# A change to a kernel

A Trainium2 kernel in raw Bass. Each change is traced through the code before it is run; then its result is given, and at the end why.

## The inputs

From the reference program:

~~~python
kernel_name = 'mk_conv_preact_d2_conv_nchw128_r4_cb332c'
~~~

The reference program's inputs, by name, type and shape:

~~~text
x: float32 [1, 32, 56, 56]
L0_conv_b_rel_table: float32 [169, 4]
L0_conv_b_qkv_w: float32 [96, 32]
L0_conv_b_proj_w: float32 [32, 32]
L0_conv_b_proj_b: float32 [32]
L0_conv_b_ln_g: float32 [32]
L0_conv_b_ln_b: float32 [32]
L0_conv_b_fc1_w: float32 [128, 32]
L0_conv_b_fc1_b: float32 [128]
L0_conv_b_fc2_w: float32 [32, 128]
L0_conv_b_fc2_b: float32 [32]
L0_conv_g_rel_table: float32 [3969, 4]
L0_conv_g_qkv_w: float32 [96, 32]
L0_conv_g_proj_w: float32 [32, 32]
L0_conv_g_proj_b: float32 [32]
L0_conv_g_ln_g: float32 [32]
L0_conv_g_ln_b: float32 [32]
L0_conv_g_fc1_w: float32 [128, 32]
L0_conv_g_fc1_b: float32 [128]
L0_conv_g_fc2_w: float32 [32, 128]
L0_conv_g_fc2_b: float32 [32]
L1_conv_W_enc: float32 [32, 256]
L1_conv_b_enc: float32 [256]
L1_conv_log_dt: float32 [256]
L1_conv_A_log_real: float32 [256, 4]
L1_conv_A_imag: float32 [256, 4]
L1_conv_C_real: float32 [256, 4]
L1_conv_C_imag: float32 [256, 4]
L1_conv_D: float32 [256]
L1_conv_W_glu: float32 [256, 512]
L1_conv_b_glu: float32 [512]
L1_conv_ln_gamma: float32 [256]
L1_conv_ln_beta: float32 [256]
L1_conv_W_dec: float32 [256, 32]
L1_conv_b_dec: float32 [32]
~~~

## The kernel

This version passes the check below. Parts that the changes do not touch are left out, as marked.

~~~python
from contextlib import ExitStack
import numpy as np
import concourse.bass as bass
from concourse import mybir
ALU = mybir.AluOpType
ACT = mybir.ActivationFunctionType
AX = mybir.AxisListType
F32 = mybir.dt.float32
F16 = mybir.dt.float16
C = 32
IMG = 56
PX = IMG * IMG
HEADS, HD = 4, 8
# ... lines 14 to 17 left out
CW = 448
# ... lines 19 to 21 left out
ZH = C + 1
ZC = 2 * ZH + 1
SIDE = {"b": 7, "g": 8}
# ... lines 25 to 27 left out
    at, where = 0, {}
# ... lines 29 to 41 left out
def vit_s4d_kernel(nc, x, x_win, consts, pick, stage_b, stage_g, s4d, w_glu, tab_b, tab_g, out):
    with ExitStack() as ctx:
        def sb(name, shape, dt=F32):
            return ctx.enter_context(nc.sbuf_tensor(name, shape, dt))
        def sem(name):
            return ctx.enter_context(nc.semaphore(name))
        ps = ctx.enter_context(nc.psum_tensor("ps", [128, 8, 512], F32))
        cst = sb("cst", [128, CONST_W])
        sel = sb("sel", [128, 128], F16)
# ... lines 51 to 56 left out
        ust = {k: sb("ust_" + k, [96, PX + 16], F16) for k in "bgs"}
# ... lines 58 to 61 left out
        bt = {k: sb("bt_" + k, [128, HEADS, 2, 64], F16) for k in "bg"}
# ... lines 63 to 66 left out
        vm = vm_buf[:, 0:2048].rearrange("p (b w h c) -> p b w h c", b=2, w=8, h=HEADS)
        fill = sb("fill", [128, 512], F16)
        mx = sb("mx", [128, 2, HEADS * 8])
        mxt = sb("mxt", [128, 2, 32])
        mxe = sb("mxe", [128, 2, 16, 32], F16)
        head_of = sb("head_of", [128, HEADS])
        col_of = sb("col_of", [128, 8])
        quad_of = sb("quad_of", [128, 4])
        half_of = sb("half_of", [128, 2])
# ... lines 76 to 82 stand in the diff
        rec = sb("rec", [128, 2, 256])
        on = sb("on", [128, 2, 448])
# ... lines 85 to 89 left out
        yn = sb("yn", [128, 448])
        wpr = {k: sb("wpr_" + k, [32, HEADS, 4, HD]) for k in "bg"}
        wpx = {k: sb("wpx_" + k, [128, 2, 32]) for k in "bg"}
        pbc = {k: sb("pbc_" + k, [128, 1]) for k in "bg"}
        im = {k: sb("im_" + k, [128, 96]) for k in "bg"}
        aff = {k: sb("aff_" + k, [128, 96]) for k in "bg"}
        cvec = {k: sb("cvec_" + k, [96, 1]) for k in "bg"}
        center16 = sb("center16", [64, 32], F16)
        x1 = sb("x1", [96, PX])
        stats = sb("stats", [96, 2, NCH, 6])
# ... lines 100 to 117 left out
        PAD = TAPS
# ... lines 119 to 133 left out
        wdg = sb("wdg", [128, 2, 32])
        wdc = sb("wdc", [128, 2, ZH])
        wdc_hl = sb("wdc_hl", [128, 2, 2 * ZH], F16)
        zs = sb("zs", [TT, 2, TPC, ZH])
        dcst = sb("dcst", [32, 1])
# ... lines 139 to 147 left out
        s_bt = {k: sem("bias_split_" + k) for k in "bg"}
        s_prep = sem("weights_prepared_dve")
        s_ws = {k: sem("qkv_split_" + k) for k in "bg"}
        s_fold = {k: sem("fold_mm_" + k) for k in "bg"}
        s_folded = {k: sem("folded_" + k) for k in "bg"}
        s_gn = sem("group_norm_dve")
        s_uhi = {k: sem("u_hi_" + k) for k in "bgs"}
        s_ulo = {k: sem("u_lo_" + k) for k in "bgs"}
# ... lines 156 to 158 left out
        s_qks = {k: sem("qk_split_" + k) for k in "bg"}
# ... lines 160 to 162 left out
        s_mx = {k: sem("row_max_" + k) for k in "bg"}
        s_mxt = {k: sem("row_max_turned_" + k) for k in "bg"}
        s_mxe = {k: sem("row_max_spread_" + k) for k in "bg"}
        s_p2 = {k: sem("turned_scores_mm_" + k) for k in "bg"}
        s_exp = {k: sem("exp_" + k) for k in "bg"}
        s_pv = {k: sem("pv_mm_" + k) for k in "bg"}
        s_ln = {k: sem("row_sum_log_" + k) for k in "bg"}
        s_rec = {k: sem("row_inverse_" + k) for k in "bg"}
        s_wpr = sem("proj_spread")
        s_const = sem("attention_constants")
        s_rstd = {k: sem("ln_rstd_" + k) for k in "bg"}
        s_img = {k: sem("image_order_" + k) for k in "bg"}
        s_on = {k: sem("attention_out_" + k) for k in "bg"}
        s_pj = {k: sem("proj_mm_" + k) for k in "bg"}
        s_sq = {k: sem("ln_square_" + k) for k in "bg"}
        s_var = {k: sem("ln_var_mm_" + k) for k in "bg"}
        s_lnv = {k: sem("ln_var_log_" + k) for k in "bg"}
        s_yn = {k: sem("ln_out_" + k) for k in "bg"}
        s_ff = {k: sem("ff_mm_" + k) for k in "bg"}
# ... lines 182 to 203 left out
        s_gws = sem("tap_weights_split")
# ... lines 205 to 238 left out
        def const(name, rows=128):
            a, w = CONST_AT[name]
            return cst[0:rows, a:a + w]
        def weight(k, name, rows=128, first=0):
            a, w = STAGE_AT[name]
            return par[k][first:rows, a:a + w]
        def s4(name, rows=128):
            a, w = S4D_AT[name]
            return p1[0:rows, a:a + w]
        def geometry(k):
# ... lines 249 to 272 stand in the diff
            return ps[:, 4 + ring[k][use] % 2, :]
# ... lines 274 to 465 left out
            def dec_weights():
                for a in range(2):
                    ins = nc.gpsimd.tensor_scalar(wdg[:, a, :], s4("wdec")[:, a * C:(a + 1) * C],
                                                  s4("gamma")[:, a:a + 1], None, ALU.mult)
                ins.then_inc(s_wd, 1)
# ... lines 471 to 525 left out
        def _(act):
# ... lines 527 to 539 left out
            def window_hi(n):
                c = slice(n * 784, (n + 1) * 784)
                nc.scalar.activation(ust["b"][:, c], x1[:, c], ACT.Identity, bias=gr[:, 0, 1:2],
                                     scale=gr[:, 0, 0:1]).then_inc(s_uhi["b"], 1)
            def window_f32(n):
                c = slice(n * 784, (n + 1) * 784)
                nc.scalar.activation(u32[32:64, c], x1[32:64, c], ACT.Identity, bias=gr[32:64, 0, 1:2],
                                     scale=gr[32:64, 0, 0:1]).then_inc(s_u32b, 1)
            def qk_hi(k, i):
                cw = geometry(k)[3]
                act.wait_ge(s_qk[k], i + 1)
                if i >= 4:
                    act.wait_ge(s_qks[k], i - 3)
                nc.scalar.copy(q_hi[:, i % 4, 0:cw], qk_bank(k, i)[:, 0:cw]).then_inc(s_qkhi[k], 1)
            def value_out(k, g):
# ... lines 555 to 605 stand in the diff
                                     bias=eps[rows, :]).then_inc(s_lnv[k], 1)
                act.wait_ge(s_lnv[k], g + 1)
# ... lines 608 to 614 stand in the diff
                for r in rows_of("b", g):
                    act.wait_ge(s_ff["b"], r + 1)
                    if r == 0:
                        act.wait_ge(s_ulop["b"], 2)
                    nc.scalar.activation(u32[:, r * cw:(r + 1) * cw], ring_bank("b", ("f", r))[0:96, 0:cw],
                                         ACT.Identity, bias=cvec["b"][:, :]).then_inc(s_ffo, 1)
            def grid_hi(r):
                act.wait_ge(s_img["b"], 5)
                src = x1[:, r * CW:(r + 1) * CW].rearrange("p (y j x) -> p j y x", y=8, x=8)
                dst = ust["g"][:, r * CW:(r + 1) * CW].rearrange("p (j y x) -> p j y x", y=8, x=8)
                nc.scalar.copy(dst, src).then_inc(s_uhi["g"], 1)
            for k in "bg":
# ... lines 627 to 636 left out
                else:
# ... lines 638 to 643 left out
                    for i in range(4, 8):
# ... lines 645 to 651 stand in the diff
                    if g >= 1:
                        ln_square(k, g - 1)
# ... lines 654 to 664 left out
                        window_f32(3)
# ... lines 666 to 688 stand in the diff
                nc.scalar.activation(ust["s"][:, c], x1[:, c], ACT.Identity, bias=gr[:, 1, 1:2],
                                     scale=gr[:, 1, 0:1]).then_inc(s_uhi["s"], 1)
                if n == 0:
                    act.wait_ge(s_padz, 1)
                    for s in range(2):
                        rows = slice(32 * s, 32 * s + 32)
# ... lines 695 to 725 left out
        def _(dve):
# ... lines 727 to 760 left out
            def fold(k):
                dve.wait_ge(s_fold[k], 1)
                for w2 in range(2):
                    nc.vector.tensor_scalar(wpx[k][:, w2, :], ps[:, 0, 0:32], head_of[:, w2:w2 + 1], None, ALU.mult)
                nc.vector.tensor_copy(pbc[k][:, :], ps[:, 0, 32:33])
                nc.vector.tensor_tensor(im[k][:, :], ps[:, 0, 64:160], const("ident_rep"),
                                        ALU.add).then_inc(s_folded[k], 1)
                dve.wait_ge(s_folded[k], 1)
                nc.vector.tensor_scalar(aff[k][:, :], im[k][:, :], weight(k, "ln_g"), None,
                                        ALU.mult).then_inc(s_folded[k], 1)
            def fold_constant(k):
                dve.wait_ge(s_fold[k], 2)
                nc.vector.tensor_tensor(cvec[k][:, :], ps[0:96, 0, 256:257], weight(k, "fc2_b", 96),
                                        ALU.add).then_inc(s_folded[k], 1)
            def split_lo(k, c, n):
# ... lines 776 to 778 left out
                else:
                    nc.vector.tensor_scalar(u32[32:64, c], x1[32:64, c], gr[32:64, j, 0:1], gr[32:64, j, 1:2],
                                            ALU.mult, ALU.add).then_inc(s_u32, 1)
# ... lines 782 to 798 left out
            def attention_constants():
# ... lines 800 to 806 left out
                ins.then_inc(s_const, 1)
            def attention_tiles():
                dve.wait_ge(s_const, 2)
                nc.vector.tensor_tensor(half_of[:, :], quad_of[:, 0:2], quad_of[:, 2:4], ALU.add)
# ... lines 811 to 819 stand in the diff
                                               in1=half_of[:, :].unsqueeze(1).broadcast_to([128, 8, 2]),
# ... lines 821 to 864 stand in the diff
                                               in1=rstd[rows, 0:cw], op0=ALU.add, op1=ALU.mult).then_inc(s_yn[k], 1)
            def residual(r):
                cw = geometry("g")[3]
                c = slice(r * cw, (r + 1) * cw)
                dve.wait_ge(s_ff["g"], r + 1)
                dve.wait_ge(s_xr, 48)
                nc.vector.scalar_tensor_tensor(out=u32[:, c], in0=ring_bank("g", ("f", r))[0:96, 0:cw],
                                               scalar=cvec["g"][:, :], in1=xr[:, c], op0=ALU.add,
                                               op1=ALU.add).then_inc(s_x1, 1)
# ... lines 874 to 877 left out
            def block_to_image(first, last):
# ... lines 879 to 887 stand in the diff
                    dve.wait_ge(s_ulop["g"], 4)
                to_image("g", 14 * r, 14 * (r + 1))
                dve.wait_ge(s_img["g"], r + 1)
                ins = nc.vector.bn_stats(stats[:, 1, r, :], x1[:, :].rearrange("p (c k) -> p c k", c=C)
                                         [:, :, 14 * r:14 * (r + 1)])
                if r == NCH - 1:
                    ins.then_inc(s_gn, 1)
# ... lines 895 to 905 left out
            def tap_sums():
# ... lines 907 to 914 left out
                for a in range(2):
                    nc.vector.tensor_scalar(edge[:, a, :], cum[:, a, :], cum[:, a, TAPS - 1:TAPS],
                                            s4("benc")[:, a:a + 1], ALU.subtract, ALU.mult)
# ... lines 918 to 934 stand in the diff
                dve.wait_ge(s_wdc, 2)
                nc.vector.tensor_tensor(wdc_hl[:, :, ZH:2 * ZH], wdc[:, :, :], wdc_hl[:, :, 0:ZH],
                                        ALU.subtract).then_inc(s_wdc, 1)
# ... lines 938 to 947 left out
            for k in "bg":
# ... lines 949 to 969 left out
                    qk_split(k, i)
# ... lines 971 to 989 stand in the diff
                    if k == "b":
# ... lines 991 to 1015 stand in the diff
                split_lo("s", slice(n * CW, (n + 1) * CW), n)
# ... lines 1017 to 1091 left out
        def _(pe):
            def fold(k):
                pe.wait_ge(s_cst, 16)
                pe.wait_ge(s_pb if k == "b" else s_pg, 16)
                bank = ps[:, 0, :]
                pe.wait_ge(s_wpr, 1 + "bg".index(k))
                nc.tensor.matmul(bank[:, 0:32], wpr[k][:, :, :, :].rearrange("p h r d -> p (h r d)"),
                                 const("center", 32)[:, 0:32], start=True, stop=True)
                nc.tensor.matmul(bank[:, 32:33], const("center", 32), weight(k, "proj_b", 32),
                                 start=True, stop=True)
                nc.tensor.matmul(bank[:, 64:160], weight(k, "fc1"), weight(k, "fc2t"), start=True,
                                 stop=True).then_inc(s_fold[k], 1)
            def fold_constant(k):
                pe.wait_ge(s_folded[k], 1)
                bank = ps[:, 0, :]
                nc.tensor.matmul(bank[0:96, 256:257], weight(k, "fc2t"), weight(k, "fc1_b"), start=True, stop=False)
                nc.tensor.matmul(bank[0:96, 256:257], im[k][0:32, :], weight(k, "ln_b", 32), start=False,
                                 stop=True).then_inc(s_fold[k], 1)
            def qk(k, i):
                cw = geometry(k)[3]
                r, a = i // 2, i % 2
                if i >= 8 and i % 4 < 2:
                    pe.wait_ge(s_mx[k], min(i // 2, 8))
                elif i >= 8:
                    pe.wait_ge(s_qks[k], i - 1)
                elif i >= 4:
                    pe.wait_ge(s_qks[k], i - 3)
# ... lines 1119 to 1127 stand in the diff
                    else:
                        pe.wait_ge(*(s_ulo["g"], r + 1) if r < 3 else (s_ulop["g"], r - 2))
                nc.tensor.matmul(qk_bank(k, i)[:, 0:cw], wst[k][:, a * 128:(a + 1) * 128],
                                 ust[k][:, r * cw:(r + 1) * cw], start=True, stop=True).then_inc(s_qk[k], 1)
            def values(k, g):
# ... lines 1133 to 1141 stand in the diff
            def scores(k, g, hp):
                s, T, n, cw = geometry(k)
                u = 2 * g + hp
                if u:
                    pe.wait_ge(s_mx[k], u)
                else:
# ... lines 1148 to 1168 stand in the diff
                ins.then_inc(s_p1[k], 1)
            def turned_scores(k, g, hp):
                s, T, n, cw = geometry(k)
                u = 2 * g + hp
# ... lines 1173 to 1213 stand in the diff
                if u:
# ... lines 1215 to 1264 stand in the diff
            def tap_weights():
                pe.wait_ge(s_gt, 2)
                for a in range(2):
                    for j in range(4):
                        ins = nc.tensor.transpose(ps[:, a, j * 128:(j + 1) * 128],
                                                  gt[:, a, j * 128:(j + 1) * 128], const("ident"))
                    ins.then_inc(s_gtm, 1)
# ... lines 1272 to 1281 stand in the diff
            fold("b")
            fold_constant("b")
            for k in "bg":
# ... lines 1285 to 1292 left out
                scores(k, 0, 1)
# ... lines 1294 to 1310 stand in the diff
                            qk(k, i)
# ... lines 1312 to 1337 stand in the diff
            keep_running(24)
            pe.wait_ge(s_first, 1)
            for n in range(NCH):
# ... lines 1341 to 1343 left out
                for a in range(2):
# ... lines 1345 to 1348 left out
                    for wt, ut in ((gw_hi, u4hi), (gw_lo, u4hi), (gw_hi, u4lo)):
# ... lines 1350 to 1353 left out
                        for j in range(4):
                            at = PAD + n * CW - 4 * j
# ... lines 1356 to 1358 left out
                    ins.then_inc(s_cv, 1)
# ... lines 1360 to 1367 stand in the diff
                m = 0
# ... lines 1369 to 1377 left out
                    ins = nc.tensor.matmul(squares(n)[:, q:q + 1], rsq[n % 2][a][:, tok], const("mean256")[:, 0:1],
                                           start=(n < last or (a == 0 and q == 0)), stop=(n < last or a == 1),
                                           skip_group_check=True)
# ... lines 1381 to 1446 left out
def _stack(parts, rows=128):
    total = sum(a.shape[1] for a in parts)
    whole = np.zeros((rows, total), np.float32)
    at = 0
# ... lines 1451 to 1458 left out
    rows = np.arange(128)
# ... lines 1460 to 1512 left out
~~~

## The check

Each version is built for the chip and then run in the instruction-level simulator with its race detector on. The run must end, and the outputs must be finite and agree with the reference within bounds. A version can fail by a data race, a semaphore race, a deadlock, NaN or inf, wrong values, a read of memory that it has not written, or a refusal by the build. The simulator fills memory that was never written with NaN and refuses most reads of bytes that still belong to an earlier tile.

## Change 1, to the kernel above

~~~diff
--- before.py
+++ after.py
@@ -76,7 +76,7 @@
         key_of = sb("key_of", [128, 2, 2])
         mask = sb("mask", [128, 16])
         negsel = sb("negsel", [128, HEADS, 64], F16)
-        ones = sb("ones", [128, 3, 32])
+        ones = sb("ones", [128, 2, 32])
         pr = sb("pr", [128, 3, 2048])
         pt = sb("pt", [128, 2, 2048])
         den = sb("den", [128, 256])
@@ -249,24 +249,38 @@
             s = SIDE[k]
             n = IMG // s
             return s, s * s, n, s * IMG
+        strips = {"b": [[(0, 0, 8), (1, 0, 8)], [(2, 0, 8), (3, 0, 8)], [(4, 0, 8), (5, 0, 8)],
+                        [(6, 0, 4), (6, 4, 4)], [(7, 0, 4), (7, 4, 4)]],
+                  "g": [[(0, 0, 7), (1, 0, 7)], [(2, 0, 7), (3, 0, 7)], [(4, 0, 7), (5, 0, 7)],
+                        [(6, 0, 4), (6, 4, 3)]]}
+        groups = {k: len(strips[k]) for k in "bg"}
         def rows_of(k, g):
-            n = IMG // SIDE[k]
-            return [r for r in (2 * g, 2 * g + 1) if r < n]
+            return sorted({r for r, _, _ in strips[k][g]})
+        def wide(k, g):
+            return strips[k][g][0][2]
+        def group_of(k, r):
+            return next(g for g in range(groups[k]) if r in rows_of(k, g))
         def ln_rows(k, g):
             first = 64 * (g % 2)
-            return slice(first, first + 32 * len(rows_of(k, g)))
-        def halves_of(k):
-            n = IMG // SIDE[k]
-            return ((0, 4), (4, n))
+            return slice(first, first + 64)
+        def halves_of(k, g):
+            return ((0, 4), (4, wide(k, g))) if wide(k, g) > 4 else ((0, wide(k, g)),)
+        def halves_done(k, g):
+            return sum(len(halves_of(k, i)) for i in range(g + 1))
+        def half_index(k, g, half):
+            return halves_done(k, g - 1) + half
+        def tiles_for(k, g):
+            return 2 * rows_of(k, g)[-1] + 2
+        def rows_done(k, g):
+            return rows_of(k, g)[-1] + 1
         def ring_uses(k):
-            n = IMG // SIDE[k]
             uses = [("v", 0)]
-            for g in range(4):
+            for g in range(groups[k]):
                 if g >= 1:
                     uses += [("n", g - 1)] + [("f", r) for r in rows_of(k, g - 1)]
-                if g < 3:
+                if g < groups[k] - 1:
                     uses.append(("v", g + 1))
-            uses += [("n", 3)] + [("f", r) for r in rows_of(k, 3)]
+            uses += [("n", groups[k] - 1)] + [("f", r) for r in rows_of(k, groups[k] - 1)]
             return uses
         ring = {k: {u: i for i, u in enumerate(ring_uses(k))} for k in "bg"}
         def ring_bank(k, use):
@@ -555,51 +569,50 @@
                 s, T, n, cw = geometry(k)
                 act.wait_ge(s_v[k], g + 1)
                 if g >= 2:
-                    act.wait_ge(s_pv[k], 2 * g - 2)
+                    act.wait_ge(s_pv[k], halves_done(k, g - 2))
                 elif k == "g":
-                    act.wait_ge(s_pv["b"], 8)
+                    act.wait_ge(s_pv["b"], halves_done("b", groups["b"] - 1))
                 else:
                     act.wait_ge(s_vmz, 1)
-                for w2 in range(len(rows_of(k, g))):
+                for w2, (r, j0, nj) in enumerate(strips[k][g]):
                     rows = slice(64 * w2, 64 * w2 + T)
-                    src = ring_bank(k, ("v", g))[rows, 0:n * C].rearrange("p (w h d) -> p w h d", h=HEADS, d=HD)
-                    ins = nc.scalar.copy(vm[rows, g % 2, 0:n, :, HD * w2:HD * w2 + HD], src)
+                    src = ring_bank(k, ("v", g))[rows, 0:nj * C].rearrange("p (w h d) -> p w h d", h=HEADS, d=HD)
+                    ins = nc.scalar.copy(vm[rows, g % 2, 0:nj, :, HD * w2:HD * w2 + HD], src)
                 ins.then_inc(s_vm[k], 1)
             def exp(k, g, hp):
-                cw = geometry(k)[3]
-                np_ = 64 * len(rows_of(k, g))
+                cw = wide(k, g) * geometry(k)[1]
                 act.wait_ge(s_p2[k], 2 * g + hp + 1)
                 if g >= 3:
-                    act.wait_ge(s_pv[k], 2 * g - 4)
+                    act.wait_ge(s_pv[k], halves_done(k, g - 3))
                 elif k == "g":
-                    act.wait_ge(s_pv["b"], 8)
-                dst = pr[0:np_, g % 3, 1024 * hp:1024 * hp + 1024].rearrange("p (h c) -> p h c", h=2)
-                nc.scalar.activation(dst[:, :, 0:cw], ps[0:np_, 2:4, 0:cw], ACT.Exp).then_inc(s_exp[k], 1)
+                    act.wait_ge(s_pv["b"], halves_done("b", groups["b"] - 1))
+                dst = pr[:, g % 3, 1024 * hp:1024 * hp + 1024].rearrange("p (h c) -> p h c", h=2)
+                nc.scalar.activation(dst[:, :, 0:cw], ps[:, 2:4, 0:cw], ACT.Exp).then_inc(s_exp[k], 1)
             def row_inverse(k, g, half):
                 T = geometry(k)[1]
-                first, last = halves_of(k)[half]
+                first, last = halves_of(k, g)[half]
                 w = (last - first) * T
-                u = 2 * g + half
+                u = half_index(k, g, half)
                 act.wait_ge(s_pv[k], u + 1)
                 if u >= 2:
                     act.wait_ge(s_on[k], u - 1)
                 elif k == "g":
-                    act.wait_ge(s_on["b"], 8)
+                    act.wait_ge(s_on["b"], halves_done("b", groups["b"] - 1))
                 nc.scalar.activation(den[:, 0:w], ps[:, 6, 256:256 + w], ACT.Ln).then_inc(s_ln[k], 1)
                 act.wait_ge(s_ln[k], u + 1)
-                nc.scalar.activation(rec[:, half, 0:w], den[:, 0:w], ACT.Exp, scale=-1.0).then_inc(s_rec[k], 1)
+                nc.scalar.activation(rec[:, u % 2, 0:w], den[:, 0:w], ACT.Exp, scale=-1.0).then_inc(s_rec[k], 1)
             def ln_square(k, g):
-                cw = geometry(k)[3]
+                cw = wide(k, g) * geometry(k)[1]
                 rows = ln_rows(k, g)
                 act.wait_ge(s_pj[k], g + 1)
                 if g >= 2:
                     act.wait_ge(s_var[k], g - 1)
                 elif k == "g":
-                    act.wait_ge(s_var["b"], 4)
+                    act.wait_ge(s_var["b"], groups["b"])
                 nc.scalar.activation(sq[rows, 0:cw], ps[rows, 7, 0:cw], ACT.Square,
                                      bias=pbc[k][rows, :]).then_inc(s_sq[k], 1)
             def ln_rstd(k, g):
-                cw = geometry(k)[3]
+                cw = wide(k, g) * geometry(k)[1]
                 rows = ln_rows(k, g)
                 act.wait_ge(s_var[k], g + 1)
                 nc.scalar.activation(lnv[rows, 0:cw], ring_bank(k, ("n", g))[rows, 0:cw], ACT.Ln,
@@ -608,7 +621,7 @@
                 if g >= 2:
                     act.wait_ge(s_yn[k], g - 1)
                 elif k == "g":
-                    act.wait_ge(s_yn["b"], 4)
+                    act.wait_ge(s_yn["b"], groups["b"])
                 nc.scalar.activation(rstd[rows, 0:cw], lnv[rows, 0:cw], ACT.Exp, scale=-0.5).then_inc(s_rstd[k], 1)
             def block_out(g):
                 cw = geometry("b")[3]
@@ -645,7 +658,8 @@
                         qk_hi("g", i)
                 value_out(k, 0)
                 act.wait_ge(s_eps, 1)
-                for g in range(4):
+                last = groups[k] - 1
+                for g in range(groups[k]):
                     exp(k, g, 0)
                     if k == "b" and g == 0:
                         window_f32(2)
@@ -666,23 +680,24 @@
                     for i in (8 + 4 * g, 9 + 4 * g):
                         if i < 2 * n:
                             qk_hi(k, i)
-                    row_inverse(k, g, 1)
+                    if len(halves_of(k, g)) > 1:
+                        row_inverse(k, g, 1)
                     if k == "b" and g >= 1:
                         block_out(g - 1)
                     for i in (10 + 4 * g, 11 + 4 * g):
                         if i < 2 * n:
                             qk_hi(k, i)
-                    if g < 3:
+                    if g < last:
                         value_out(k, g + 1)
-                    if k == "g" and g == 3:
+                    if k == "g" and g == last - 1:
                         for a in range(2):
                             act.wait_ge(s_gtm, a + 1)
                             nc.scalar.copy(gw_hi[:, :, a * 128:(a + 1) * 128],
                                            ps[:, a, :].rearrange("p (j d) -> p j d", j=4)).then_inc(s_gwc, 1)
-                ln_square(k, 3)
-                ln_rstd(k, 3)
+                ln_square(k, last)
+                ln_rstd(k, last)
                 if k == "b":
-                    block_out(3)
+                    block_out(last)
             act.wait_ge(s_gn, 8)
             for n in range(NCH):
                 c = slice(n * CW, (n + 1) * CW)
@@ -811,9 +826,9 @@
                 nc.vector.tensor_scalar(negsel[:, :, :], head_of[:, :].unsqueeze(2).broadcast_to([128, HEADS, 64]),
                                         -8.0, None, ALU.mult)
                 for i in range(2):
-                    nc.vector.tensor_copy(ones[:, i, :].rearrange("p (r w d) -> p r w d", r=2, w=2),
-                                          key_of[:, i, :].unsqueeze(1).unsqueeze(3).broadcast_to([128, 2, 2, 8]))
-                nc.vector.tensor_copy(ones[:, 2, :], key_of[:, 1, 0:1].broadcast_to([128, 32])).then_inc(s_const, 1)
+                    ins = nc.vector.tensor_copy(ones[:, i, :].rearrange("p (r w d) -> p r w d", r=2, w=2),
+                                              key_of[:, i, :].unsqueeze(1).unsqueeze(3).broadcast_to([128, 2, 2, 8]))
+                ins.then_inc(s_const, 1)
                 dve.wait_ge(s_const, 3)
                 nc.vector.scalar_tensor_tensor(out=mask[:, :].rearrange("p (j a) -> p j a", a=2),
                                                in0=col_of[:, :].unsqueeze(2).broadcast_to([128, 8, 2]), scalar=0.125,
@@ -821,44 +836,44 @@
                                                op0=ALU.mult, op1=ALU.mult).then_inc(s_const, 1)
                 dve.wait_ge(s_const, 4)
             def row_max(k, g, hp):
-                s, T, n, cw = geometry(k)
-                np_ = 64 * len(rows_of(k, g))
+                T, n = geometry(k)[1], wide(k, g)
                 dve.wait_ge(s_p1[k], 2 * g + hp + 1)
                 if k == "b" and g == 0 and hp == 0:
                     dve.wait_ge(s_mxz, 1)
-                m = mx[0:np_, g % 2, 16 * hp:16 * hp + 16].rearrange("p (h j) -> p h j", h=2)
-                nc.vector.tensor_reduce(m[:, :, 0:n], ps[0:np_, 0:2, 0:cw].rearrange("p h (j m) -> p h j m", m=T),
+                m = mx[:, g % 2, 16 * hp:16 * hp + 16].rearrange("p (h j) -> p h j", h=2)
+                nc.vector.tensor_reduce(m[:, :, 0:n], ps[:, 0:2, 0:n * T].rearrange("p h (j m) -> p h j m", m=T),
                                         AX.X, ALU.max).then_inc(s_mx[k], 1)
             def spread_max(k, g):
-                np_ = 64 * len(rows_of(k, g))
                 dve.wait_ge(s_mx[k], 2 * g + 2)
-                nc.vector.transpose(mxt[0:np_, g % 2, :], mx[0:np_, g % 2, :]).then_inc(s_mxt[k], 1)
+                nc.vector.transpose(mxt[:, g % 2, :], mx[:, g % 2, :]).then_inc(s_mxt[k], 1)
                 dve.wait_ge(s_mxt[k], g + 1)
                 if g >= 2:
                     dve.wait_ge(s_p2[k], 2 * g - 2)
                 elif k == "g":
-                    dve.wait_ge(s_p2["b"], 8)
-                nc.vector.tensor_tensor(mxe[0:np_, g % 2, :, :],
-                                        mxt[0:np_, g % 2, :].unsqueeze(1).broadcast_to([np_, 16, 32]),
-                                        mask[0:np_, :].unsqueeze(2).broadcast_to([np_, 16, 32]),
+                    dve.wait_ge(s_p2["b"], 2 * groups["b"])
+                w = 2 * wide(k, g)
+                nc.vector.tensor_tensor(mxe[:, g % 2, 0:w, :],
+                                        mxt[:, g % 2, :].unsqueeze(1).broadcast_to([128, w, 32]),
+                                        mask[:, 0:w].unsqueeze(2).broadcast_to([128, w, 32]),
                                         ALU.mult).then_inc(s_mxe[k], 1)
             def attention_out(k, g, half):
                 T = geometry(k)[1]
-                first, last = halves_of(k)[half]
+                first, last = halves_of(k, g)[half]
                 w = (last - first) * T
-                dve.wait_ge(s_rec[k], 2 * g + half + 1)
+                u = half_index(k, g, half)
+                dve.wait_ge(s_rec[k], u + 1)
                 if g >= 2:
                     dve.wait_ge(s_pj[k], g - 1)
                 elif k == "g":
-                    dve.wait_ge(s_pj["b"], 4)
-                nc.vector.tensor_tensor(on[:, g % 2, first * T:last * T], ps[:, 6, 0:w], rec[:, half, 0:w],
+                    dve.wait_ge(s_pj["b"], groups["b"])
+                nc.vector.tensor_tensor(on[:, g % 2, first * T:last * T], ps[:, 6, 0:w], rec[:, u % 2, 0:w],
                                         ALU.mult).then_inc(s_on[k], 1)
             def layer_norm(k, g):
-                cw = geometry(k)[3]
+                cw = wide(k, g) * geometry(k)[1]
                 rows = ln_rows(k, g)
                 dve.wait_ge(s_rstd[k], g + 1)
                 if g >= 2:
-                    dve.wait_ge(s_ff[k], 2 * g - 2)
+                    dve.wait_ge(s_ff[k], rows_done(k, g - 2))
                 elif k == "g":
                     dve.wait_ge(s_ff["b"], 8)
                 nc.vector.scalar_tensor_tensor(out=yn[rows, 0:cw], in0=ps[rows, 7, 0:cw], scalar=pbc[k][rows, :],
@@ -879,9 +894,6 @@
                 cw = geometry("b")[3]
                 dve.wait_ge(s_ffo, last)
                 to_image("b", first * cw // C, last * cw // C)
-            def row_to_image(r):
-                residual(r)
-                image_row(r)
             def image_row(r):
                 dve.wait_ge(s_x1, r + 1)
                 if r == 0:
@@ -918,17 +930,18 @@
                     ins = nc.vector.tensor_tensor(ybias[:, a:a + 1], cum[:, a, TAPS - 1:TAPS],
                                                   s4("benc")[:, a:a + 1], ALU.mult)
                 ins.then_inc(s_edge, 1)
-            def s4d_weights():
+            def tap_split():
                 for a in range(2):
                     dve.wait_ge(s_gwc, a + 1)
                     nc.vector.tensor_tensor(gw_lo[:, :, a * 128:(a + 1) * 128],
                                             ps[:, a, :].rearrange("p (j d) -> p j d", j=4),
                                             gw_hi[:, :, a * 128:(a + 1) * 128], ALU.subtract).then_inc(s_gws, 1)
+            def dec_weights():
                 dve.wait_ge(s_wdm, 1)
                 for a in range(2):
-                    nc.vector.tensor_tensor(wdc[:, a, 0:C], wdg[:, a, :], ps[:, 2, 0:C], ALU.subtract)
+                    nc.vector.tensor_tensor(wdc[:, a, 0:C], wdg[:, a, :], ps[:, 0, 0:C], ALU.subtract)
                     nc.vector.tensor_copy(wdc[:, a, C:C + 1], const("mean256")[:, 0:1])
-                nc.vector.tensor_tensor(dcst[:, :], ps[0:32, 2, 64:65], s4("b_dec", 32),
+                nc.vector.tensor_tensor(dcst[:, :], ps[0:32, 0, 64:65], s4("b_dec", 32),
                                         ALU.add).then_inc(s_wdc, 1)
                 dve.wait_ge(s_wdc, 1)
                 nc.vector.tensor_copy(wdc_hl[:, :, 0:ZH], wdc[:, :, :]).then_inc(s_wdc, 1)
@@ -971,19 +984,25 @@
                 if k == "b":
                     dve.wait_ge(s_abs, 1)
                     nc.vector.reciprocal(tk[:, 21, :], tk[:, 19, :]).then_inc(s_tapin, 1)
-                for g in range(4):
-                    if g < 3:
+                last = groups[k] - 1
+                for g in range(groups[k]):
+                    if g < last:
                         row_max(k, g + 1, 0)
                         row_max(k, g + 1, 1)
                     if g >= 1:
                         layer_norm(k, g - 1)
                     attention_out(k, g, 0)
-                    if g < 3:
+                    if g < last:
                         spread_max(k, g + 1)
                     for i in (8 + 4 * g, 9 + 4 * g):
                         if i < 2 * n:
                             qk_split(k, i)
-                    attention_out(k, g, 1)
+                    if k == "g" and g == last:
+                        dec_weights()
+                    if k == "g" and g >= 1:
+                        residual(rows_of("g", g - 1)[0])
+                    if len(halves_of(k, g)) > 1:
+                        attention_out(k, g, 1)
                     for i in (10 + 4 * g, 11 + 4 * g):
                         if i < 2 * n:
                             qk_split(k, i)
@@ -991,25 +1010,27 @@
                         if g == 0:
                             split_bias("g")
                             split_weights("g")
-                        if g == 2:
+                        if g == last - 1:
                             fold("g")
-                        if g == 3:
+                        if g == last:
                             fold_constant("g")
                         if g >= 1:
-                            block_to_image(2 * g - 2, 2 * g)
+                            block_to_image(rows_of("b", g - 1)[0], rows_done("b", g - 1))
                     else:
-                        if g == 2:
+                        if g >= 1:
+                            first, second = rows_of("g", g - 1)
+                            image_row(first)
+                            residual(second)
+                            image_row(second)
+                        if g == 1:
                             tap_sums()
-                        if g == 3:
-                            s4d_weights()
-                        if g >= 1:
-                            for r in rows_of("g", g - 1):
-                                row_to_image(r)
-                layer_norm(k, 3)
+                        if g == last - 1:
+                            tap_split()
+                layer_norm(k, last)
                 if k == "g":
-                    row_to_image(6)
+                    residual(6)
+                    image_row(6)
                 else:
-                    block_to_image(6, 7)
                     block_to_image(7, 8)
             group_norm(1, 5)
             for n in range(NCH):
@@ -1119,9 +1140,9 @@
                 elif i == 0 and k == "g":
                     pe.wait_ge(s_ffo, 8)
                 elif i == 2 and k == "g":
-                    pe.wait_ge(s_on["b"], 8)
+                    pe.wait_ge(s_on["b"], halves_done("b", groups["b"] - 1))
                 elif i == 3 and k == "g":
-                    pe.wait_ge(s_yn["b"], 4)
+                    pe.wait_ge(s_yn["b"], groups["b"])
                 if a == 0:
                     if k == "b":
                         pe.wait_ge(*(s_ulo["b"], r // 2 + 1) if r < 4 else (s_ulop["b"], r // 2 - 1))
@@ -1133,9 +1154,11 @@
                 s, T, n, cw = geometry(k)
                 wait_ring_free(pe, k, ("v", g))
                 bank = ring_bank(k, ("v", g))
-                for j in range(n):
-                    for w2, r in enumerate(rows_of(k, g)):
-                        at = (r * n + j) * T
+                for j in range(wide(k, g)):
+                    for w2, (r, j0, nj) in enumerate(strips[k][g]):
+                        if j >= nj:
+                            continue
+                        at = (r * n + j0 + j) * T
                         ins = nc.tensor.matmul(bank[64 * w2:64 * w2 + T, j * C:(j + 1) * C], ust[k][:, at:at + T],
                                                wst[k][:, 256:288], start=True, stop=True)
                 ins.then_inc(s_v[k], 1)
@@ -1148,21 +1171,23 @@
                     pe.wait_ge(s_folded[k], 3)
                     pe.wait_ge(s_sel, 16)
                     pe.wait_ge(s_bt[k], 2)
-                np_ = 64 * len(rows_of(k, g))
+                nw = wide(k, g)
                 if g >= 2:
                     pe.wait_ge(s_qks[k], min(4 * g + 4, 2 * n))
                 for hh in range(2):
                     h = 2 * hp + hh
-                    nc.tensor.matmul(ps[0:np_, hh, 0:cw].rearrange("p (w m) -> p w m", m=T), sel[:, 0:np_],
-                                     bt[k][:, h, 0:1, 0:T].broadcast_to([128, n, T]), start=True, stop=True)
-                pe.wait_ge(s_qks[k], min(4 * g + 4, 2 * n))
-                for j in range(n):
+                    nc.tensor.matmul(ps[:, hh, 0:nw * T].rearrange("p (w m) -> p w m", m=T), sel[:, :],
+                                     bt[k][:, h, 0:1, 0:T].broadcast_to([128, nw, T]), start=True, stop=True)
+                pe.wait_ge(s_qks[k], tiles_for(k, g))
+                for j in range(nw):
                     for i in range(2):
-                        for w2, r in enumerate(rows_of(k, g)):
+                        for w2, (r, j0, nj) in enumerate(strips[k][g]):
+                            if j >= nj:
+                                continue
                             hh = (i + w2) % 2
                             h = 2 * hp + hh
                             hr = slice(32 * h, 32 * h + 32)
-                            win = slice((r * n + j) * T, (r * n + j + 1) * T)
+                            win = slice((r * n + j0 + j) * T, (r * n + j0 + j + 1) * T)
                             ins = nc.tensor.matmul(ps[64 * w2:64 * w2 + T, hh, j * T:(j + 1) * T],
                                                    qs[hr, win], ks[hr, win],
                                                    start=False, stop=True, skip_group_check=True)
@@ -1173,41 +1198,41 @@
                 if u:
                     pe.wait_ge(s_exp[k], u)
                 elif k == "g":
-                    pe.wait_ge(s_exp["b"], 8)
-                nr = len(rows_of(k, g))
+                    pe.wait_ge(s_exp["b"], 2 * groups["b"])
+                nw = wide(k, g)
                 for hh in range(2):
                     h = 2 * hp + hh
-                    nc.tensor.matmul(ps[0:64 * nr, 2 + hh, 0:cw].rearrange("p (w m) -> p w m", m=T),
-                                     bt[k][:, h, 0:nr, :].rearrange("p w m -> p (w m)"),
-                                     sel[:, 0:T].unsqueeze(1).broadcast_to([128, n, T]), start=True, stop=True)
-                for j in range(n):
+                    nc.tensor.matmul(ps[:, 2 + hh, 0:nw * T].rearrange("p (w m) -> p w m", m=T),
+                                     bt[k][:, h, :, :].rearrange("p w m -> p (w m)"),
+                                     sel[:, 0:T].unsqueeze(1).broadcast_to([128, nw, T]), start=True, stop=True)
+                for j in range(nw):
                     for i in range(2):
-                        for w2, r in enumerate(rows_of(k, g)):
+                        for w2, (r, j0, nj) in enumerate(strips[k][g]):
+                            if j >= nj:
+                                continue
                             hh = (i + w2) % 2
                             h = 2 * hp + hh
                             hr = slice(32 * h, 32 * h + 32)
-                            win = slice((r * n + j) * T, (r * n + j + 1) * T)
+                            win = slice((r * n + j0 + j) * T, (r * n + j0 + j + 1) * T)
                             nc.tensor.matmul(ps[64 * w2:64 * w2 + T, 2 + hh, j * T:(j + 1) * T],
                                              ks[hr, win], qs[hr, win],
                                              start=False, stop=True, skip_group_check=True)
                 pe.wait_ge(s_const, 4)
                 pe.wait_ge(s_mxe[k], g + 1)
                 for i in range(2):
-                    for w2 in range(nr):
+                    for w2 in range(2):
                         hh = (i + w2) % 2
                         rows = slice(64 * w2, 64 * w2 + 64)
-                        m = mxe[rows, g % 2, 0:2 * n, :].rearrange("p (j a) l -> p j (a l)", a=2)
-                        ins = nc.tensor.matmul(ps[64 * w2:64 * w2 + T, 2 + hh, 0:cw].rearrange("p (w m) -> p w m", m=T),
+                        m = mxe[rows, g % 2, 0:2 * nw, :].rearrange("p (j a) l -> p j (a l)", a=2)
+                        ins = nc.tensor.matmul(ps[64 * w2:64 * w2 + T, 2 + hh, 0:nw * T].rearrange("p (w m) -> p w m", m=T),
                                                negsel[rows, 2 * hp + hh, 0:T], m[:, :, 0:T],
                                                start=False, stop=True, skip_group_check=True)
                 ins.then_inc(s_p2[k], 1)
             def attend(k, g, half):
                 s, T, n, cw = geometry(k)
-                first, last = halves_of(k)[half]
-                nr = len(rows_of(k, g))
-                rows = slice(0, 64 * nr)
+                first, last = halves_of(k, g)[half]
                 w = (last - first) * T
-                u = 2 * g + half
+                u = half_index(k, g, half)
                 if half == 0:
                     pe.wait_ge(s_exp[k], 2 * g + 2)
                     pe.wait_ge(s_vm[k], g + 1)
@@ -1215,50 +1240,54 @@
                     pe.wait_ge(s_on[k], u)
                 else:
                     pe.wait_ge(s_qks[k], 7)
-                p = pr[rows, g % 3, :].rearrange("p (h c) -> p h c", h=HEADS)
-                weights = ones[rows, 2 if nr == 1 else "bg".index(k), :]
+                p = pr[:, g % 3, :].rearrange("p (h c) -> p h c", h=HEADS)
+                weights = ones[:, "bg".index(k), :]
                 for h in range(HEADS):
                     nc.tensor.matmul(ps[32 * h:32 * h + 32, 6, 256:256 + w], weights, p[:, h, first * T:last * T],
                                      start=True, stop=True)
                 for j in range(first, last):
                     at = (j - first) * T
                     for h in range(HEADS):
-                        ins = nc.tensor.matmul(ps[32 * h:32 * h + 32, 6, at:at + T], vm[rows, g % 2, j, h, :],
+                        ins = nc.tensor.matmul(ps[32 * h:32 * h + 32, 6, at:at + T], vm[:, g % 2, j, h, :],
                                                p[:, h, j * T:(j + 1) * T], start=True, stop=True)
                 ins.then_inc(s_pv[k], 1)
             def project(k, g):
-                cw = geometry(k)[3]
-                nr = len(rows_of(k, g))
+                cw, T = geometry(k)[3], geometry(k)[1]
                 if g >= 2:
                     pe.wait_ge(s_yn[k], g - 1)
                 elif g == 0:
                     pe.wait_ge(s_qks[k], 8)
                     pe.wait_ge(s_prep, 1)
-                pe.wait_ge(s_on[k], 2 * g + 2)
                 first = 64 * (g % 2)
-                nc.tensor.matmul(ps[first:first + 32 * nr, 7, 0:cw],
-                                 wpx[k][:, 0:nr, :].rearrange("p w c -> p (w c)"), on[:, g % 2, 0:cw],
-                                 start=True, stop=False, skip_group_check=True)
-                for w2, r in enumerate(rows_of(k, g)):
-                    ins = nc.tensor.matmul(ps[first + 32 * w2:first + 32 * w2 + 32, 7, 0:cw], center16[:, :],
-                                           ust[k][0:64, r * cw:(r + 1) * cw], start=False, stop=True,
-                                           skip_group_check=True)
-                ins.then_inc(s_pj[k], 1)
+                for w2, (r, j0, nj) in enumerate(strips[k][g]):
+                    at = r * cw + j0 * T
+                    nc.tensor.matmul(ps[first + 32 * w2:first + 32 * w2 + 32, 7, 0:nj * T], center16[:, :],
+                                     ust[k][0:64, at:at + nj * T], start=True, stop=False, skip_group_check=True)
+                pe.wait_ge(s_on[k], halves_done(k, g))
+                nc.tensor.matmul(ps[first:first + 64, 7, 0:wide(k, g) * T],
+                                 wpx[k][:, :, :].rearrange("p w c -> p (w c)"), on[:, g % 2, 0:wide(k, g) * T],
+                                 start=False, stop=True, skip_group_check=True).then_inc(s_pj[k], 1)
             def variance(k, g):
-                cw = geometry(k)[3]
+                cw = wide(k, g) * geometry(k)[1]
                 rows = ln_rows(k, g)
                 wait_ring_free(pe, k, ("n", g))
                 pe.wait_ge(s_sq[k], g + 1)
                 nc.tensor.matmul(ring_bank(k, ("n", g))[rows, 0:cw], const("blockmean")[rows, rows],
                                  sq[rows, 0:cw], start=True, stop=True).then_inc(s_var[k], 1)
             def feed_forward(k, r):
-                s, T, n, cw = geometry(k)
-                pe.wait_ge(s_yn[k], r // 2 + 1)
-                q = r % 4
+                T, n, cw = geometry(k)[1:]
+                g = group_of(k, r)
+                pe.wait_ge(s_yn[k], g + 1)
                 wait_ring_free(pe, k, ("f", r))
-                nc.tensor.matmul(ring_bank(k, ("f", r))[0:96, 0:cw], aff[k][32 * q:32 * q + 32, :],
-                                 yn[32 * q:32 * q + 32, 0:cw].rearrange("p (j t) -> p t j", t=T),
-                                 start=True, stop=True).then_inc(s_ff[k], 1)
+                for w2, (row, j0, nj) in enumerate(strips[k][g]):
+                    if row != r:
+                        continue
+                    rows = slice(64 * (g % 2) + 32 * w2, 64 * (g % 2) + 32 * w2 + 32)
+                    ins = nc.tensor.matmul(ring_bank(k, ("f", r))[0:96, 0:cw]
+                                           .rearrange("p (t j) -> p t j", j=n)[:, :, j0:j0 + nj], aff[k][rows, :],
+                                           yn[rows, 0:nj * T].rearrange("p (j t) -> p t j", t=T),
+                                           start=True, stop=True, skip_group_check=nj < n)
+                ins.then_inc(s_ff[k], 1)
             def keep_running(count):
                 for _ in range(count):
                     nc.tensor.matmul(ps[:, 3, :], fill[:, 0:128], fill[:, :], start=True, stop=True)
@@ -1272,10 +1301,10 @@
             def decoder_weights():
                 pe.wait_ge(s_wd, 1)
                 for a in range(2):
-                    nc.tensor.matmul(ps[:, 2, 0:C], const("mean256"), wdg[:, a, :], start=(a == 0),
+                    nc.tensor.matmul(ps[:, 0, 0:C], const("mean256"), wdg[:, a, :], start=(a == 0),
                                      stop=(a == 1))
                 for a in range(2):
-                    ins = nc.tensor.matmul(ps[0:32, 2, 64:65], s4("wdec")[:, a * C:(a + 1) * C],
+                    ins = nc.tensor.matmul(ps[0:32, 0, 64:65], s4("wdec")[:, a * C:(a + 1) * C],
                                            s4("beta")[:, a:a + 1], start=(a == 0), stop=(a == 1))
                 ins.then_inc(s_wdm, 1)
             pe.wait_ge(s_fill, 1)
@@ -1294,17 +1323,21 @@
                 for i in range(4, 8):
                     qk(k, i)
                 values(k, 0)
-                for g in range(4):
+                last = groups[k] - 1
+                for g in range(groups[k]):
                     turned_scores(k, g, 0)
                     if g >= 1:
                         project(k, g - 1)
-                    if g < 3:
+                    if g < last:
                         scores(k, g + 1, 0)
                     turned_scores(k, g, 1)
                     if g >= 1:
                         variance(k, g - 1)
-                    if g < 3:
+                    if g < last:
                         scores(k, g + 1, 1)
+                    if k == "g" and g == last:
+                        pe.wait_ge(s_gws, 2)
+                        decoder_weights()
                     attend(k, g, 0)
                     for i in (8 + 4 * g, 9 + 4 * g):
                         if i < 2 * n:
@@ -1312,26 +1345,24 @@
                     if g >= 1:
                         for r in rows_of(k, g - 1):
                             feed_forward(k, r)
-                    if g == 2 and k == "b":
-                        pe.wait_ge(s_mx[k], 8)
-                        fold("g")
-                    attend(k, g, 1)
+                    if g == last - 1:
+                        pe.wait_ge(s_mx[k], 2 * groups[k])
+                        if k == "b":
+                            fold("g")
+                        else:
+                            tap_weights()
+                    if len(halves_of(k, g)) > 1:
+                        attend(k, g, 1)
                     for i in (10 + 4 * g, 11 + 4 * g):
                         if i < 2 * n:
                             qk(k, i)
-                    if g < 3:
+                    if g < last:
                         values(k, g + 1)
-                    if g == 3:
-                        if k == "b":
-                            fold_constant("g")
-                        else:
-                            pe.wait_ge(s_mx[k], 8)
-                            tap_weights()
-                            pe.wait_ge(s_exp[k], 8)
-                            decoder_weights()
-                project(k, 3)
-                variance(k, 3)
-                for r in rows_of(k, 3):
+                    if k == "b" and g == last:
+                        fold_constant("g")
+                project(k, last)
+                variance(k, last)
+                for r in rows_of(k, last):
                     feed_forward(k, r)
             pe.wait_ge(s_gws, 2)
             pe.wait_ge(s_wdc, 3)
@@ -1360,8 +1391,8 @@
             pe.wait_ge(s_wgs, 2)
             pe.wait_ge(s_we, 2)
             pe.wait_ge(s_x1, NCH)
-            pe.wait_ge(s_yn["g"], 4)
-            pe.wait_ge(s_on["g"], 8)
+            pe.wait_ge(s_yn["g"], groups["g"])
+            pe.wait_ge(s_on["g"], halves_done("g", groups["g"] - 1))
             def glu(n, half, a, bank, done):
                 c = slice(n * CW, (n + 1) * CW)
                 o = (half * 2 + a) * 128
~~~

### Trace

1. The hunks, in order.
- `ones` shrinks to [128, 2, 32].
- New `strips`, `groups` (b=5, g=4) and half counters; `ln_rows` is always 64 wide; the ring (banks 4/5) follows `groups`.
- ACT: `value_out`, `exp`, `row_inverse`, `ln_*` use strip widths, `exp` on 128 rows; `rec` slot becomes `u % 2`; the `gw_hi` copy moves to g == last-1.
- DVE: `ones[:, 2]` goes; `mxe` written `0:w`; `s4d_weights` splits into `tap_split` and `dec_weights` (bank 2 → bank 0); `residual` moves earlier.
- PE: strip addressing; `project` swaps its start order in bank 7; `feed_forward` writes strided strips; `decoder_weights` goes to bank 0; `fold("g")` and `tap_weights` move.

2. Counts. b: T=49, n=8, wide = 8,8,8,4,4, `halves_done` = 2,4,6,7,8. g: T=64, n=7, wide = 7,7,7,4, `halves_done` = 2,4,6,7. `rows_of("b")` = [0,1],[2,3],[4,5],[6],[7], so `s_ff["b"]` and `s_ffo` still reach 8, and `s_img["b"]` gets 4 in-loop calls plus `block_to_image(7, 8)` = 5, matching `act.wait_ge(s_img["b"], 5)`. `s_mx`, `s_p2`, `s_exp` reach 10 for b and 8 for g, equal to the `2 * groups` waits. `s_on["g"]` ends at 7, and the closing wait asks for 7.

3. The short strip `(6, 4, 3)` in g group 3: wide is 4, nj is 3. Is window slot j=3 of rows 64:128 unwritten? In `scores` the `sel × bt` matmul writes `ps[:, hh, 0:256]` on all 128 partitions with `start=True`; `turned_scores` does likewise in banks 2/3, so max and exp see finite bias values. `vm[64:128, 1, 3, :, 8:16]` is not refreshed but was written by group 1 (`0:7`). Stale, finite, and it only feeds the w2=1 output for columns 192:256.

4. `project("g", 3)`, bank 7. The w2=1 `center16` matmul writes partitions 96:128, columns 0:192, `start=True`. The Trainium skill, "PSUM — Partial Sum Buffer", states that such a matmul clears the written-bits of the whole bank on the quadrants it writes, and a later matmul without the flag overwrites where the bit is clear. The `wpx` matmul therefore adds on 0:192 and overwrites 192:256 there; w2=0 sits in quadrant 64:96 and is independent. `feed_forward` reads `yn[rows, 0:nj * T]`, so the junk column block is dropped.

5. The early bank-7 writes in `project` now precede `pe.wait_ge(s_on…)`. Do they hit ACT/DVE reads of the same quadrants? Group g-2 used them; `pe.wait_ge(s_yn[k], g - 1)` stands first, and `s_yn` follows `s_rstd`, `s_var`, `s_sq`. For g=0 and 1 the quadrants last held `qk` data if `qk_bank` maps there; `qk_bank` is left out. `pe.wait_ge(s_qks[k], 8)` stays ahead of them. Group g-1 reads other quadrants. Closed by those two waits.

6. `feed_forward` for b row 6 (group 3, w2=0,1): two matmuls write one ring bank, partitions 0:96, from `aff`/`yn` rows 64:96 and 96:128. These are different row tiles. The same PSUM page warns that two TensorE writes from different row tiles of one tiling mode into one bank × quadrant collide on silicon, and no wait separates them. The same holds for b row 7 (rows 0:32, 32:64) and g row 6. The bytes are disjoint (j 0:4 against 4:8), both overwrite, and both are on one engine in program order. Whether the race detector reports this pair is not shown. This stays open as a possible bank conflict. The `start=True` of the second clears only bits; nothing accumulates later.

7. Bank 0/1 traffic for b. At g=3 PE runs `scores(b,4,1)`, then `pe.wait_ge(s_mx, 10)` and `fold("g")`. DVE issues `row_max(b,4,0/1)` at the top of its g=3 trip, needing only `s_p1` 9 and 10, so the wait is met. `qk` with `i % 4 < 2` runs only for i ≤ 13 (g=0: 8,9; g=1: 12,13). At i=8 the wait is `s_mx ≥ 4`, the last `scores(1,1)` read; i=12 waits 6. The next `scores(g+1,0)` with group ≥ 2 waits `s_qks ≥ min(4g+4, 2n)` first. Group 3 waits 16, group 4 waits 16: all tiles split. DVE `fold("g")` reads bank 0 columns 0:160; PE `fold_constant` waits `s_folded["g"] ≥ 1` before writing column 256.

8. Bank 0/1 for g. At g=2 `tap_weights` follows `s_mx["g"] ≥ 8` and `s_gt ≥ 2`. `s_gt` derives from left-out code; `tap_sums` moved earlier (g == 1), and whether it or its waits stall is not visible. ACT copies `gw_hi` at the end of its g=2 trip after `value_out(g,3)`, which needs `values(g,3)` from PE's same trip. DVE `tap_split` waits `s_gwc`, so ACT and DVE reads of a bank are serial per `a`; ACT on bank 1 overlaps DVE on bank 0 only. PE g=3 waits `s_gws ≥ 2` before `decoder_weights` overwrites bank 0. Is that a cycle? `tap_split` sits behind `image_row`/`residual` of rows 2,3, needing `s_ff["g"] ≥ 4`, given in PE's g=2 trip. No cycle.

9. `dec_weights` on DVE at g=3 follows `attention_out(g,3,0)`, which needs `attend(g,3,0)`; PE issues `decoder_weights` before it, so `s_wdm` is met. The second group's `start=True` at column 64 clears bits after the first group has finished. `pe.wait_ge(s_wdc, 3)` guards later bank-0 reuse.

10. The early `residual(rows_of("g", g-1)[0])` waits `s_ff["g"] ≥ r+1`. PE order: `attend(g,0)`, the `qk` tiles `8 + 4 * g` and `9 + 4 * g` where `i < 2 * n`, `feed_forward` rows, `attend(g,1)` where there is a second half. The first row needs `s_yn` (DVE issued `layer_norm` earlier) and `wait_ring_free`, which is left out. Ring order v(g), n(g-1), f(r0), f(r1), v(g+1): f(r0) follows v(g) (ACT), f(r1) follows n(g-1) (ACT), v(g+1) follows f(r0), released by the early residual. `s_x1` still counts rows in order 0..6. If `wait_ring_free` hard-codes `r // 2` or four groups it would mismatch for b; its lines are not printed.

11. `rec[:, u % 2]`: `act.wait_ge(s_on[k], u - 1)` frees the slot of u-2. b u = 6, 7 alternate correctly. `layer_norm(b,4)` writes `yn[0:64]` after `s_ff ≥ rows_done(2)` = 6, the readers of group 2. `exp(b,4)` reuses `pr` slot 1 after `s_pv ≥ 4`; `value_out(b,4)` reuses `vm` slot 0 after `s_pv ≥ 6`. `on` slot: `s_pj ≥ g - 1`. `mx` slot reuse: `row_max(g+1)` writes the slot `spread_max(g-1)` transposed, and `dve.wait_ge(s_mxt…)` retired that. The narrower `mx` write leaves stale finite columns, masked by `mask[:, 0:w]` selection.

12. `s_const`: the increment now rides the second `ones` copy; the total is unchanged.

13. Weighing. All printed counts agree, the partial strip touches only written finite data, and no cycle appears. The riskiest new accesses are the bank-0 overwrite by `decoder_weights`, closed by `pe.wait_ge(s_gws, 2)`, and the paired row-tile writes of step 6, which no line closes but which are disjoint same-engine writes; `wait_ring_free` is unseen. The forecast is a pass, with a bank-conflict report as the next most likely result.

Verdict before the run: it passes the check (chance of passing: 62 in 100).

### Result

The version failed with a data race.

~~~text
PsumBankConflict: PSUM bank conflict (core 0): PE WRITE(ps) and the earlier PE WRITE(ps) both use PSUM bank 5, partitions 0-31, and nothing orders them: the earlier instruction is PE instruction #863 and engine PE is only synchronized with PE instructions through #842. PSUM collision: two Tensor Engine matmuls from different row tiles (stationary operands at SBUF partitions 64 and 96, tiling mode 32x128) write the same PSUM bank quadrant (partitions 0-95 and 0-95) without ordering. The PE array runs different row tiles of one tiling mode concurrently; on trn2 this is NRT error 1004 (PSUM_COLLISION) at 4 or more fp32 columns per matmul and silently wrong sums at 1-2 columns.
Prior Instruction I-2635 :  PE Matmult wait:S[v_out_b]>=5 out=[dt.float32@ps_set+2560:[[4096, 96], [8, 49], [1, 4]]] in=[dt.float32@yn_set+28672:[[448, 32], [1, 49], [49, 4]], dt.float32@aff_b_set+6144:[[96, 32], [1, 96]]] start_tensor_calc=True stop_tensor_calc=True tile_size=(32, 128) tile_position=(64, 0) 
Current Instruction I-2636 :  PE Matmult out=[dt.float32@ps_set+2564:[[4096, 96], [8, 49], [1, 4]]] in=[dt.float32@yn_set+43008:[[448, 32], [1, 49], [49, 4]], dt.float32@aff_b_set+9216:[[96, 32], [1, 96]]] start_tensor_calc=True stop_tensor_calc=True tile_size=(32, 128) tile_position=(96, 0)  update:S[ff_mm_b]++1
~~~

## Trying a fix

Step 6 found this: #863 (`v_out_b` >= 5) is strip `(6, 0, 4)` from SBUF partition 64, and the next matmul is `(6, 4, 4)` from 96. Both write bank 5, partitions 0-95. The second must wait for the first's completion, in every split row.

~~~diff
--- before.py
+++ after.py
@@ -180,4 +180,5 @@
         s_yn = {k: sem("ln_out_" + k) for k in "bg"}
         s_ff = {k: sem("ff_mm_" + k) for k in "bg"}
+        s_strip = {k: sem("ff_first_strip_" + k) for k in "bg"}
         s_x1 = sem("x1_ready")
         s_act = sem("tap_act")
@@ -1284,8 +1285,12 @@
                         continue
                     rows = slice(64 * (g % 2) + 32 * w2, 64 * (g % 2) + 32 * w2 + 32)
+                    if j0 > 0:
+                        pe.wait_ge(s_strip[k], sum(j > 0 for part in strips[k] for q, j, _ in part if q <= r))
                     ins = nc.tensor.matmul(ring_bank(k, ("f", r))[0:96, 0:cw]
                                            .rearrange("p (t j) -> p t j", j=n)[:, :, j0:j0 + nj], aff[k][rows, :],
                                            yn[rows, 0:nj * T].rearrange("p (j t) -> p t j", t=T),
                                            start=True, stop=True, skip_group_check=nj < n)
+                    if j0 + nj < n:
+                        ins.then_inc(s_strip[k], 1)
                 ins.then_inc(s_ff[k], 1)
             def keep_running(count):
~~~

The first strip's matmul now increments `s_strip`, and the second waits for 1 (b row 6), 2 (b row 7) or 1 (g row 6), so its write follows a completed one. `s_ff` still rises once per row, on the last strip. No cycle arises, since the increment is earlier on the same queue. Two semaphores are added, likely within the limit. A second fault in the reordered g side or in left-out waits is the main remaining risk. Chance of passing: 77 in 100.

The patched version passed the check.

The run confirms that a completion wait between a split row's two matmuls clears the conflict; the patched version was not run on a chip. The patch cures the fault, since the ordering it adds is what the hardware needs. It gives up the overlap of the two strips' matmuls, in b rows 6 and 7 and g row 6, and keeps the strip layout. The run does not test the wait for each split row alone.

## Why change 1 failed

The Trainium skill, "PSUM — Partial Sum Buffer", gives the rule that decides the case: software must order writes from different row tiles of one tiling mode into one bank × quadrant. At 49 × 4 = 196 columns per matmul, a trn2 chip is exposed to `PSUM_COLLISION` (not run). Before the change each row had one matmul, after `wait_ring_free`, and a group's two rows used alternate banks.

The trace in hindsight. Step 6 found the exact pair, cited the rule and noted that "no wait separates them". It then weakened the finding: "The bytes are disjoint (j 0:4 against 4:8), both overwrite, and both are on one engine in program order." Step 13 repeated this as "disjoint same-engine writes" and forecast a pass.

Neither excuse holds. The cited page guards PSUM by bank × quadrant, not by address. Program order fixes which matmul starts and ends first, but different row tiles can still overlap in time. The assumption left unchecked was that the detector might ignore the pair. In the failing version the `for w2` loop has its waits before it and its one increment after it, so the pair is unordered on every schedule. Step 13 had to rank it as the failure. The patched version passed with the pair of each split row ordered and nothing else changed, so no second fault of another kind was hidden from this check.

To carry over. When two matmuls write the same PSUM bank and share a quadrant, as when a change splits one matmul into several, compare the start partitions of their SBUF operands. If they lie in different row tiles of one tiling mode and neither a wait on the first one's completion nor an explicit drain separates them, count it as a bank conflict, even with disjoint columns and program order on PE.
